# A change to a kernel

A Trainium2 kernel in raw Bass. Each change is traced through the code before it is run; then its result is given, and at the end why.

## The inputs

The reference program's inputs, by name, type and shape:

~~~text
x: float32 [2, 1024, 256]
ctx_1024: float32 [2, 77, 256]
fside_1x16xSxS2_0: float32 [1, 16, 1024, 77]
mask_Bx1x1xS2_ff0: float32 [2, 1, 1, 77]
L0_attn_Wq: float32 [256, 256]
L0_attn_Wk: float32 [256, 256]
L0_attn_Wv: float32 [256, 256]
L0_attn_Wff: float32 [256, 256]
L0_attn_bff: float32 [256]
L0_xattn_Wq: float32 [256, 1024]
L0_xattn_Wk: float32 [256, 1024]
L0_xattn_Wv: float32 [256, 1024]
L0_xattn_Wo: float32 [1024, 256]
L0_xattn_bo: float32 [256]
L0_ffn_ln_g: float32 [256]
L0_ffn_ln_b: float32 [256]
L0_ffn_attn_w: float32 [256, 256]
L0_ffn_attn_b: float32 [256]
L0_ffn_gate_w: float32 [256, 8]
L0_ffn_w1: float32 [8, 256, 1024]
L0_ffn_b1: float32 [8, 1024]
L0_ffn_w2: float32 [8, 1024, 256]
L0_ffn_b2: float32 [8, 256]
L0_ffn_next_w: float32 [256, 256]
L0_ffn_next_b: float32 [256]
L1_attn_adj_rows: int32 [32768]
L1_attn_adj_cols: int32 [32768]
L1_attn_adj_vals: float32 [32768]
L1_attn_wq: float32 [256, 64]
L1_attn_wk: float32 [256, 64]
L1_attn_wv_w: float32 [256, 256]
L1_attn_wv_b: float32 [256]
L1_attn_qkv_w: float32 [256, 1536]
L1_attn_out_w: float32 [512, 256]
L1_attn_out_b: float32 [256]
L1_attn_conv_w: float32 [8, 1, 33, 1]
L1_xattn_Wq: float32 [256, 1024]
L1_xattn_Wk: float32 [256, 1024]
L1_xattn_Wv: float32 [256, 1024]
L1_xattn_Wo: float32 [1024, 256]
L1_ffn_Wg: float32 [8, 256, 256]
L1_ffn_Wu: float32 [8, 256, 256]
L1_ffn_Wd: float32 [8, 256, 256]
L1_ffn_Wr: float32 [256, 8]
L1_ffn_temperature: float32 [1]
~~~

## The kernel

This version passes the check below. Parts that the changes do not touch are left out, as marked.

~~~python
import math
from contextlib import ExitStack
import numpy as np
import concourse.bass as bass
from concourse import mybir
F32 = mybir.dt.float32
F32R = mybir.dt.float32r
BF16 = mybir.dt.bfloat16
I32 = mybir.dt.int32
ALU = mybir.AluOpType
ACT = mybir.ActivationFunctionType
AX = mybir.AxisListType.X
# ... lines 13 to 27 left out
    def wait_ge(self, signal, n):
        self.wait_value(signal, signal.base + n * signal.step)
# ... lines 30 to 33 left out
    def step(self, ins, signal=None):
# ... lines 35 to 45 left out
        orders = [self.lasting() for _ in range(5)]
        self.pe, self.dve, self.act, self.pool, self.sp = [
            Engine(e, o) for e, o in zip((nc.tensor, nc.vector, nc.scalar, nc.gpsimd, nc.sync), orders)]
        self.orders = orders
# ... lines 50 to 86 left out
def mm(pe, o, l, r, first=True, last=True):
    return pe.e.matmul(o, l, r, start=first, stop=last, skip_group_check=True)
# ... lines 89 to 100 left out
def dma(q, o, i):
    return q.e.dma_start(raw(o), raw(i))
# ... lines 103 to 107 left out
class Edges:
# ... lines 109 to 169 left out
        ins = ts(v, self.PL[:, 2:3], self.PL[:, 0:1], 64.0, None, ALU.is_lt, None)
# ... lines 171 to 175 left out
        ins = ts(v, self.PL[:, 2:3], self.PL[:, 2:3], 2.0 ** 100, None, ALU.mult, None)
# ... lines 177 to 194 left out
        ins = ts(v, self.GP[:, 1:2], self.PL[:, 0:1], -log4, 95 * log4, ALU.mult, ALU.add)
# ... lines 196 to 242 left out
    def lot_dve(self, v, i):
        lot = slice(64 * i, 64 * i + 64)
# ... lines 245 to 290 left out
        ins = v.e.bn_stats(SA[:, i, 0:6], K.X[:, i, :])
    v.step(ins)
    for i in range(16):
        ins = v.e.bn_aggr(SA[:, i, 6:8], SA[:, i, 0:6])
# ... lines 295 to 302 left out
def stage_a(K, block):
    A, X, XT, ident, bank = K.A, K.X, K.XT, K.ident, K.bank
    pe, v, s, g, sp = K.pe, K.dve, K.act, K.pool, K.sp
# ... lines 306 to 315 left out
    HL = K.HL
# ... lines 317 to 321 left out
    WV = sb(c, "a_WV", [128, 2, 256])
# ... lines 323 to 334 left out
    m_in = [K.landing() for _ in range(2)]
# ... lines 336 to 344 left out
    ROOTS = (slice(0, 8), *(slice(t, t + 1) for t in range(8, 16)))
# ... lines 346 to 355 left out
        for kt in range(3):
# ... lines 357 to 359 left out
        for kt in range(3, 8):
# ... lines 361 to 376 left out
        for kt in range(8):
# ... lines 378 to 463 left out
    def tensor(_):
        free = {}
        def bank_free(bk):
            if bk in free:
                pe.wait_ge(*free[bk])
        for job in jobs:
            kind, *a = job
            bk = place.get(job)
            if kind == "xt":
                i, = a
                pe.wait_ge(ident_pool, 1)
                bank_free(bk)
# ... lines 476 to 478 left out
            elif kind == "prep":
                b, gi, half, which = a
                W = WP[which]
                src = slice(b * 1024 + half * 512, b * 1024 + half * 512 + 512)
                pe.wait_ge(wp_dve, which + 1)
                bank_free(bk)
# ... lines 485 to 488 left out
            elif kind == "prep_v":
                b, kt = a
                src = slice(b * 1024 + kt * 128, b * 1024 + kt * 128 + 128)
                pe.wait_ge(wv_in, 1)
                bank_free(bk)
# ... lines 494 to 497 left out
            elif kind == "ctx":
                b, = a
                pe.wait_ge(cx_in, 1)
                bank_free(bk)
# ... lines 502 to 505 left out
            elif kind == "edges":
                bank_free(bk)
                E.setup_pe(pe, ident[:, :], bank(bk))
                free[bk] = (E.vp_dve, 1)
            elif kind == "sums":
                bank_free(bk)
                E.sum_two_pe(pe, a[0], bank(bk))
                free[bk] = (E.part_act, a[0] + 1)
            elif kind == "s":
# ... lines 515 to 520 left out
                bank_free(bk)
                for e in range(2):
                    rows = slice(64 * e, 64 * e + 48)
                    ins = mm(pe, bank(bk + e), QS[k % 3][rows, cc, qh * 512 + qt * 128:qh * 512 + qt * 128 + 128],
                             KS[k % 3][rows, cc, 512 * kh:512 * kh + 512])
                ins.then_inc(*smax_pe.up())
                free[bk] = (smax_dve, nth[job])
            elif kind == "m":
                u, = a
                pe.wait_ge(mrow_dve, u + 1)
                bank_free(bk)
                pe.e.transpose(bank(bk)[0:16, 0:128], MM[:, :], ident[:, :]).then_inc(*mrow_pe.up())
                free[bk] = (mt_act, u + 1)
            elif kind == "st":
# ... lines 535 to 538 left out
                pe.wait_ge(m_in[u % 2], 2 * (u // 2 + 1))
                bank_free(bk)
                rows = slice(64 * e, 64 * e + 64)
                mm(pe, bank(bk), KS[k % 3][rows, cc, kt * 128:kt * 128 + 128],
                   QS[k % 3][rows, cc, qh * 512:qh * 512 + 512]).then_inc(*st_pe.up())
                free[bk] = (st_act, nth[job])
            elif kind == "pv":
# ... lines 546 to 549 left out
                if kt == 0:
                    bank_free(7)
# ... lines 552 to 557 left out
            elif job == ("scale", 15):
                pe.wait_ge(ou_act, 16)
                bank_free(bk)
# ... lines 561 to 563 left out
            elif kind == "out":
# ... lines 565 to 571 left out
                bank_free(bk)
# ... lines 573 to 576 left out
            elif kind == "turn":
                i, = a
                bank_free(bk)
# ... lines 580 to 582 left out
    def vector(_):
# ... lines 584 to 593 left out
        for job in jobs:
            kind, *a = job
            bk = place.get(job)
            if kind == "prep":
                b, gi, half, which = a
                H, L = HL[2 * which], HL[2 * which + 1]
                cols = slice(half * 512, half * 512 + 512)
# ... lines 601 to 603 left out
                tt(v, L[:, cols], bank(bk), H[:, cols].bitcast(F32), ALU.subtract).then_inc(*prep_dve.up())
# ... lines 605 to 630 left out
            elif kind == "scale" and a[0] == 15:
# ... lines 632 to 634 left out
                for h in range(2):
                    cols = slice(256 * h, 256 * h + 256)
                    ins = v.e.reciprocal(RB[1][:, cols], bank(bk)[:, cols])
                    v.step(ins, rb_dve)
                    tt(v, OT[:, 3, 512 + 256 * h:768 + 256 * h], OU[1][:, cols], RB[1][:, cols], ALU.mult).then_inc(
# ... lines 640 to 658 left out
    def stack(q, k, part):
# ... lines 660 to 664 left out
        S, parts = ((QS, (0, 1, 0)), (KS, (2, 2, 3)))[part % 2]
        e, r = divmod(part // 2, 3)
        rows = slice(64 * (k % 2) + 32 * e, 64 * (k % 2) + 32 * e + 32)
        dma(q, S[i][64 * e + 16 * r:64 * e + 16 * r + 16, :, :], HL[parts[r]][rows, :]).then_inc(*stack_in[i].up())
    def scalar(_):
        s.wait_ge(eps_pool, 1)
        for job in jobs:
# ... lines 672 to 681 left out
            elif kind == "prep":
                b, gi, half, which = a
                cols = slice(half * 512, half * 512 + 512)
# ... lines 685 to 687 left out
                s.e.copy(HL[2 * which][:, cols], bank(bk)).then_inc(*prep_act.up())
# ... lines 689 to 776 left out
    def sync(_):
# ... lines 778 to 791 left out
        for job in jobs:
# ... lines 793 to 816 left out
            elif kind == "m":
# ... lines 818 to 822 left out
                for e in range(2):
                    dma(sp, QS[(4 * b + g4) % 3][64 * e + 48:64 * e + 49, :, qh * 512:qh * 512 + 512],
                        mdram[u % 2][8 * e:8 * e + 8, :].rearrange("(o c t) q -> o c (t q)", o=1, c=2)).then_inc(
                        *m_in[u % 2].up())
# ... lines 827 to 860 left out
def stage_ctx(K, block, pre, scale, W, gate=None):
    A, X, XT, CT, bank = K.A, K.X, K.XT, K.CT, K.bank
    pe, v, s, g, sp = K.pe, K.dve, K.act, K.pool, K.sp
# ... lines 864 to 905 left out
    groups = [slice(0, 6), slice(6, 12), slice(12, 16)]
    thirds = [range(0, 3), range(3, 6), range(6, 8)]
    rows = [128] * 9 + [80]
# ... lines 909 to 998 left out
    def tensor(_):
        K.behind(pe)
        free = {}
        def bank_free(bk):
            for signal, n in free.get(bk, ()):
                pe.wait_ge(signal, n)
        for job in jobs:
            kind, *a = job
            bk = place.get(job)
            if kind in ("k", "vt"):
# ... lines 1009 to 1012 left out
                bank_free(bk)
# ... lines 1014 to 1019 left out
            elif kind == "wt":
                q, = a
                pe.wait_ge(W.wq_in, 2)
                bank_free(bk)
# ... lines 1024 to 1030 left out
            elif kind == "m":
# ... lines 1032 to 1035 left out
                for e in range(2):
                    bank_free(bk + e)
# ... lines 1038 to 1044 left out
            elif kind == "u":
# ... lines 1046 to 1048 left out
                for e in range(2):
                    bank_free(bk + e)
# ... lines 1051 to 1057 left out
            elif kind == "scores":
# ... lines 1059 to 1063 left out
                for bk, gr in enumerate(groups):
                    bank_free(bk)
# ... lines 1066 to 1071 left out
            elif kind in ("front", "lturn"):
                t, = a
                bank_free(7)
                gate.tensor(t, 7)
                free[7] = [(gate.xt_act, t + 1)]
            elif kind == "turn":
# ... lines 1078 to 1080 left out
                for q in range(3):
                    bk = 3 + q
                    bank_free(bk)
                    for j in range(4 if q < 2 else 2):
                        n = rows[4 * q + j]
# ... lines 1086 to 1089 left out
            elif kind == "out":
# ... lines 1091 to 1093 left out
                bank_free(6)
                for j in range(10):
                    ins = mm(pe, bank(6)[:, 0:256], PT[0:rows[j], i % 2, j, :], UO[i // 8][0:rows[j], j, :], j == 0, j == 9)
                ins.then_inc(*wo_pe.up())
                free[6] = [(y_dve, i + 1)]
            elif kind == "xt":
                i, = a
                bank_free(7)
# ... lines 1102 to 1119 left out
    def vector(_):
        K.behind(v)
        for job in jobs:
# ... lines 1123 to 1201 left out
            elif kind == "xt" and first:
                i, = a
                cols = slice(128 * i, 128 * i + 128)
                v.wait_ge(xt_act, i + 1)
                v.wait_ge(u_pe, 8)
                tt(v, K.fine[i // 8][:, :, 128 * (i % 8):128 * (i % 8) + 128], halves(bank(7)[:, 0:256]),
                   K.coarse[:, :, cols].bitcast(F32), ALU.subtract).then_inc(*xl_dve.up())
            elif kind == "norm":
                q, = a
                four = slice(4 * (q % 2), 4 * (q % 2) + 4)
# ... lines 1212 to 1216 left out
    def scalar(_):
        K.behind(s)
        for job in jobs:
# ... lines 1220 to 1283 left out
            elif kind == "root":
                q, = a
                four = slice(4 * (q % 2), 4 * (q % 2) + 4)
# ... lines 1287 to 1343 left out
def stage_c(K, block):
    A, X, XT, ident, bank = K.A, K.X, K.XT, K.ident, K.bank
    pe, v, s, g, sp = K.pe, K.dve, K.act, K.pool, K.sp
# ... lines 1347 to 1350 left out
    QH = [sb(c, f"c_QH{i}", [128, 512], F32R) for i in range(3)]
    QL = [sb(c, f"c_QL{i}", [128, 512], F32R) for i in range(3)]
    KH = [sb(c, f"c_KH{i}", [128, 1024], F32R) for i in range(2)]
    KL = [sb(c, f"c_KL{i}", [128, 1024], F32R) for i in range(2)]
    MR = [sb(c, f"c_MR{i}", [128, 512], F32R) for i in range(3)]
    ON = sb(c, "c_ON", [128, 128], F32R)
# ... lines 1357 to 1376 left out
    m_in = [K.landing() for _ in range(2)]
# ... lines 1378 to 1503 left out
            if t < 16:
                yield "out", t
                yield "send", 1
            if t < 17:
                yield "root", t - 8
                yield "norm", t - 1
            if t > 9:
                yield "turn", t - 2
    ROOTS = (slice(0, 8), *(slice(t, t + 1) for t in range(8, 16)))
    def turn_bank(t):
        return 7 if t < 8 else 6 + t % 2
    jobs = list(schedule())
    nth = numbered(jobs)
    def chained(w):
        return w + 1 - directs(w)
    def directs(w):
        return sum(map(direct, range(w + 1)))
    def added(t):
        w, n = divmod(t, 8)
        return (acc_dve, leads(w) + max(n, 1)) if n <= lead(w) else (acc_pool, 7 * w - leads(w) + n - lead(w))
    def tensor(_):
        K.behind(pe)
        free = {}
        def bank_free(bk):
            if bk in free:
                pe.wait_ge(*free[bk])
        def product(w, P, bk, src):
            b = P // 8
            pe.wait_ge(ws_dve, 2 * P + 2 - w)
            if b:
                pe.wait_ge(fine_in, 2 if P > 8 else 1)
            fine = WVF if P > 8 else WOF
            high, low = WS[w]
            parts = [(W, part, k) for k in range(2) for W, part in (
                (high, XH[k][:, src]), (low, XH[k][:, src]), (high, fine[:, k, src.start - 1024 * b:src.stop - 1024 * b]))]
            for q, (W, part, k) in enumerate(parts):
                ins = mm(pe, bank(bk), W[:, k, :], part, q == 0, q == 5)
            return ins
        for job in jobs:
            kind, *a = job
            if kind == "prep_k":
                P, half = a
                b, p = divmod(P, 8)
                bk = prep_bank(P, True)
                src = slice(b * 1024 + half * 512, b * 1024 + half * 512 + 512)
                bank_free(bk)
                product(1, P, bk, src).then_inc(*k_pe.up())
                free[bk] = (kl_dve, nth[job])
            elif kind == "prep_q":
                w, = a
                b, u = divmod(w, 16)
                p, qh = divmod(u, 2)
                bk = prep_bank(w // 2, False)
                src = slice(b * 1024 + qh * 512, b * 1024 + qh * 512 + 512)
                bank_free(bk)
                product(0, w // 2, bk, src).then_inc(*q_pe.up())
                free[bk] = (ql_dve, w + 1)
            elif kind == "s":
                w, j = a
                P = w // 2
                kh, qt = divmod(j, 4)
                pe.wait_ge(qh_act, w + 1)
                pe.wait_ge(kh_act, 2 * P + kh + 1)
                bank_free(0)
                for h in range(2):
                    rows = slice(64 * h, 64 * h + 64)
                    ins = mm(pe, bank(h), QH[w % 3][rows, qt * 128:qt * 128 + 128],
                             KH[P % 2][rows, 512 * kh:512 * kh + 512])
                ins.then_inc(*smax_pe.up())
                free[0] = (smax_dve, nth[job])
            elif kind == "m":
                w, = a
                pe.wait_ge(mrow_dve, w + 1)
                bank_free(7)
                pe.e.transpose(bank(7)[0:8, 0:128], MM[:, :], ident[:, :]).then_inc(*mrow_pe.up())
                free[7] = (mt_dve, w + 1)
            elif kind == "st":
                w, kt = a
                P, t = w // 2, 8 * w + kt
                bk = 2 + 2 * (t % 2)
# ... lines 1584 to 1598 stand in the diff
                w, kt = a
                b, u = divmod(w, 16)
                p, t = u // 2, 8 * w + kt
                pe.wait_ge(st_act, t + 2)
                pe.wait_ge(v_act, 8 * (b + 1))
                pe.wait_ge(v_dve, 8 * (b + 1))
                if kt == 0:
                    bank_free(6)
                for i in range(2):
                    for h in range(2):
                        ins = mm(pe, bank(6)[64 * h:64 * h + 64, :], VV[:, kt + i, 128 * p + 64 * h:128 * p + 64 * h + 64],
                                 PB[(t + i) % NP][:, h, :], kt + i == 0, kt + i == 7)
                ins.then_inc(*pv_pe.up())
                free[6] = (ou_act, w + 1)
            elif kind == "sum":
                w, = a
                pe.wait_ge(acc_dve, leads(w + 1))
                if lead(w) < 7:
                    pe.wait_ge(acc_pool, 7 * (w + 1) - leads(w + 1))
                bank_free(7)
                for h in range(2):
                    ins = mm(pe, bank(7)[64 * h:64 * h + 64, :], K.onesf[:, 0:64], AC[w % 2][:, h, :])
                ins.then_inc(*sum_pe.up())
                free[7] = (rb_dve, directs(w)) if direct(w) else (sr_act, chained(w))
            elif kind == "turn_x":
                b, kt = a
                bk = x_bank(b, kt)
                bank_free(bk)
                transposed(K, pe, X, 8 * b + kt, bk, xv_pe)
                free[bk] = (xv_act, nth[job])
            elif kind == "prep_v":
                b, kt = a
                xk = halves(K.LS[:, kt % 4, :])
                pe.wait_ge(xv_act, nth[job])
                for h in range(2):
                    bk = 2 + 2 * (kt % 2) + h
                    bank_free(bk)
                    mm(pe, bank(bk), xk[:, 0, :], W0.WV[:, 0, 512 * h:512 * h + 512], True, False)
                    mm(pe, bank(bk), xk[:, 1, :], W0.WV[:, 1, 512 * h:512 * h + 512], False, True).then_inc(*v_pe.up())
                    free[bk] = (v_dve if h else v_act, nth[job])
            elif kind == "out":
                t, = a
                bk = 2 + t % 4
                pe.wait_ge(ot_pool, 16 * (t // 8) + 15 + t % 8 // 4)
                pe.wait_ge(wo_in, 1)
                bank_free(bk)
                for p in range(8):
                    ins = mm(pe, bank(bk)[:, 0:256], OT[:, p, t % 8 * 128:t % 8 * 128 + 128], W0.WO[:, p, :], p == 0, p == 7)
                ins.then_inc(*wo_pe.up())
                free[bk] = (wo_dve, t + 1)
            elif kind == "turn":
                t, = a
                bk = turn_bank(t)
                bank_free(bk)
                pe.wait_ge(norm_done, t + 1)
                transposed(K, pe, X, t, bk, xt_pe)
                free[bk] = (xt_act, t + 1)
    def x_bank(b, kt):
        return (0 if b else 6) + kt % 2
    def prep_bank(P, key):
        return 7 if P or key else 6
    def weight(w, P, k):
        return (W0.WQ, W0.WK)[w][k][:, P % 8 * 128:P % 8 * 128 + 128]
    def vector(_):
        K.behind(v)
        for job in jobs:
            kind, *a = job
            if kind == "fine":
                P, w = a
                v.wait_ge(ws_act, 2 * P + 2 - w)
                for k in range(2):
                    ins = tt(v, WS[w][1][:, k, :], weight(w, P, k), WS[w][0][:, k, :].bitcast(F32), ALU.subtract)
                ins.then_inc(*ws_dve.up())
            elif kind == "prep_k":
                P, half = a
                cols = slice(half * 512, half * 512 + 512)
                v.wait_ge(kh_act, nth[job])
                tt(v, KL[P % 2][:, cols], bank(prep_bank(P, True)), KH[P % 2][:, cols].bitcast(F32), ALU.subtract).then_inc(*kl_dve.up())
            elif kind == "prep_q":
                w, = a
                v.wait_ge(qh_act, w + 1)
                tt(v, QL[w % 3][:, :], bank(prep_bank(w // 2, False)), QH[w % 3][:, :].bitcast(F32), ALU.subtract).then_inc(*ql_dve.up())
# ... lines 1681 to 1745 left out
    def scalar(_):
        K.behind(s)
        for job in jobs:
            kind, *a = job
            if kind == "coarse":
                P, w = a
                if P and w:
                    s.wait_ge(k_pe, 2 * P)
                elif P:
                    s.wait_ge(q_pe, 2 * P)
                if P % 8 == 1:
                    s.wait_ge(v_pe, 16 * (P // 8 + 1))
                for k in range(2):
                    ins = s.e.copy(WS[w][0][:, k, :], weight(w, P, k))
                ins.then_inc(*ws_act.up())
            elif kind == "prep_k":
                P, half = a
                cols = slice(half * 512, half * 512 + 512)
                s.wait_ge(k_pe, nth[job])
                if P > 1:
                    s.wait_ge(st_pe, 16 * (P - 1))
                s.e.copy(KH[P % 2][:, cols], bank(prep_bank(P, True))).then_inc(*kh_act.up())
            elif kind == "prep_q":
# ... lines 1769 to 1772 left out
                s.e.copy(QH[w % 3][:, :], bank(prep_bank(w // 2, False))).then_inc(*qh_act.up())
# ... lines 1774 to 1776 left out
                s.wait_ge(st_pe, t + 1)
                if t >= NP:
                    s.wait_ge(pv_pe, (t - NP) // 2 + 1)
                    s.wait_ge(*added(t - NP))
                s.e.activation(PB[t % NP][:, :, :].rearrange("p h n -> p (h n)"), bank(2 + 2 * (t % 2), 2), ACT.Exp,
                               scale=0.125).then_inc(*st_act.up())
            elif kind == "turn_ou":
                w, = a
                b, u = divmod(w, 16)
                p, qh = divmod(u, 2)
                s.wait_ge(pv_pe, 4 * (w + 1))
                if b:
                    s.wait_ge(wo_pe, 8)
                else:
                    s.wait_ge(K.fine_out, 1)
                s.e.copy(OT[:, p, qh * 512:qh * 512 + 512], bank(6)).then_inc(*ou_act.up())
            elif kind == "sum" and not direct(a[0]):
                w, = a
                s.wait_ge(sum_pe, w + 1)
                if chained(w) > 1:
                    s.wait_ge(s_out, 2 * (chained(w) - 1))
                s.e.copy(SR[:, :], bank(7)).then_inc(*sr_act.up())
            elif kind == "turn_x":
                b, kt = a
                s.wait_ge(xv_pe, nth[job])
                if kt < 4:
                    s.wait_ge(q_pe, 16 * b + 2)
                if nth[job] > 4:
                    s.wait_ge(v_pe, 2 * (nth[job] - 4))
                s.e.copy(halves(K.LS[:, kt % 4, :]), halves(bank(x_bank(b, kt))[:, 0:256])).then_inc(*xv_act.up())
            elif kind == "prep_v":
                b, kt = a
                s.wait_ge(v_pe, 2 * nth[job] - 1)
                if b:
                    s.wait_ge(pv_pe, 64)
                s.e.copy(VV[:, kt, 0:512], bank(2 + 2 * (kt % 2))).then_inc(*v_act.up())
            elif kind == "root":
                r, = a
                s.wait_ge(var_dve, r + 1)
                s.e.activation(K.SA[:, ROOTS[r], 9], K.SA[:, ROOTS[r], 7], ACT.Sqrt,
                               bias=K.epsc[:, 0:1]).then_inc(*sd_act.up())
            elif kind == "turn":
                t, = a
                s.wait_ge(xt_pe, t + 1)
                s.e.copy(XT[:, :, t * 128:t * 128 + 128], halves(bank(turn_bank(t))[:, 0:256])).then_inc(*xt_act.up())
    def gpsimd(_):
        K.behind(g)
        g.step(g.e.memset(ON[:, :].bitcast(F32), 1.0))
        for i in range(3):
            g.step(g.e.memset(MR[i][:, :].bitcast(F32), 0.0), fill_pool)
        for job in jobs:
            kind, *a = job
            if kind == "send":
                E.send(g, a[0])
            elif kind == "acc":
                w, kt = a
                t = 8 * w + kt
                g.wait_ge(st_act, t + 1)
                g.wait_ge(acc_dve, leads(w + 1))
                g.step(tt(g, AC[w % 2][:, :, :], AC[w % 2][:, :, :], PB[t % NP][:, :, :], ALU.add), acc_pool)
            elif kind == "scale":
                w, = a
                b, u = divmod(w, 16)
                p, qh = divmod(u, 2)
                ot = OT[:, p, qh * 512:qh * 512 + 512]
                if direct(w):
                    g.wait_ge(rb_dve, directs(w))
                else:
                    g.wait_ge(r_in, 2 * chained(w))
                g.wait_ge(ou_act, w + 1)
                g.step(tt(g, ot, ot, RB[w % 2][:, :], ALU.mult), ot_pool)
    def sync(_):
        K.behind(sp)
        for job in jobs:
            kind, *a = job
            if kind == "m":
                w, = a
                sp.wait_ge(mt_dve, w + 1)
                dma(sp, mdram[w % 2], MT[:, w % 2, :]).then_inc(*m_out[w % 2].up())
                sp.wait_ge(m_out[w % 2], w // 2 + 1)
# ... lines 1857 to 1864 stand in the diff
                n, = a
                if n == 3:
                    sp.wait_ge(q_pe, 32)
                    K.consts.load(sp, A)
                elif n == 1:
                    sp.wait_ge(q_pe, 18)
                    dma(sp, W0.WO, A["L0_xattn_Wo"].rearrange("(c p) n -> p c n", p=128)).then_inc(*wo_in.up())
                else:
                    sp.wait_ge(K.fine_out, 1)
                    if n:
                        sp.wait_ge(v_pe, 32)
                    else:
                        sp.wait_ge(q_pe, 16)
                    dma(sp, WVF if n else WOF, K.fdram).then_inc(*fine_in.up())
            elif kind == "spread":
                w, = a
                sp.wait_ge(sr_act, chained(w))
                for h in range(2):
                    dma(sp, sdram[h:h + 1, :], SR[64 * h:64 * h + 1, :]).then_inc(*s_out.up())
                sp.wait_ge(s_out, 2 * chained(w))
                if chained(w) > 1:
                    sp.wait_ge(rq_dve, chained(w) - 1)
                dma(sp, SQ[:, :], sdram.rearrange("h (p k) -> (h p) k", k=8)).then_inc(*s_in.up())
            elif kind == "recip":
                w, = a
                sp.wait_ge(rq_dve, chained(w))
                dma(sp, rdram, RQ[:, :]).then_inc(*r_out.up())
                sp.wait_ge(r_out, chained(w))
                if w > 1:
                    sp.wait_ge(ot_pool, w - 1)
                for h in range(2):
                    dma(sp, RB[w % 2][64 * h:64 * h + 64, :],
                        rdram[64 * h:64 * h + 64, :].rearrange("p k -> (p k)").rearrange("(o n) -> o n", o=1).broadcast_to(
                            [64, 512])).then_inc(*r_in.up())
    K.run(block, tensor, vector, scalar, gpsimd, sync)
    c.close()
def row(K, name, n=256):
    return K.A[name].rearrange("(o d) -> o d", o=1).broadcast_to([128, n])
class Consts:
    def __init__(self, K):
        self.CR = K.over("f_CR", "LS", 0, [84, 128], F32)
        self.AW = K.over("f_AW", "LS", 512, [128, 2, 256], F32)
        self.cr_in, self.aw_in = K.lasting(16), K.lasting(16)
    def load(self, sp, A):
        for place, name in ((slice(0, 64), "L0_ffn_b1"), (slice(64, 80), "L0_ffn_b2")):
            dma(sp, self.CR[place, :], A[name].rearrange("e (f p) -> (e f) p", p=128)).then_inc(*self.cr_in.up())
        for place, name in ((slice(80, 82), "L0_ffn_ln_g"), (slice(82, 84), "L0_ffn_ln_b")):
            dma(sp, self.CR[place, :], A[name].rearrange("(f p) -> f p", p=128)).then_inc(*self.cr_in.up())
        dma(sp, self.AW[:, :, :], A["L0_ffn_attn_w"].rearrange("(c p) n -> p c n", p=128)).then_inc(*self.aw_in.up())
def stage_f(K, block):
    A, X, XT, bank = K.A, K.X, K.XT, K.bank
    pe, v, s, g, sp = K.pe, K.dve, K.act, K.pool, K.sp
    c = ExitStack()
    sb = K.sb
    GT = sb(c, "f_GT", [128, 2, 2048])
    NW = sb(c, "f_NW", [128, 2, 256])
    AB = sb(c, "f_AB", [128, 256])
    NBB = sb(c, "f_NB", [128, 256])
    W1 = [sb(c, f"f_W1{i}", [128, 2, 1024]) for i in range(2)]
    W2 = [sb(c, f"f_W2{i}", [128, 8, 256]) for i in range(2)]
    HT = [sb(c, f"f_HT{i}", [128, 8, 256]) for i in range(2)]
    YT = [sb(c, f"f_YT{i}", [128, 2, 256]) for i in range(2)]
    TN = sb(c, "f_TN", [128, 4, 256])
    TM = sb(c, "f_TM", [128, 4, 256])
    CC = sb(c, "f_CC", [128, 84])
    CR, AW = K.consts.CR, K.consts.AW
    cr_in, aw_in = K.consts.cr_in, K.consts.aw_in
    rows_in, nw_in, ahead_in = [K.landing() for _ in range(3)]
    w1_in = [K.landing() for _ in range(2)]
    w2_in = [K.landing() for _ in range(2)]
    cc_pe, cc_dve, sd_act, n_dve, nt_pe, nt_act = K.signals(6)
    a_pe, a_dve, at_dve, gt_pe, gt_act = K.signals(5)
    h_pe, h_act, y_pe, y_dve, o_pe, o_dve, gelu_act, sum_dve = K.signals(8)
    var_dve, root_act, x_dve, xt_pe, xt_act, xl_dve = K.signals(6)
    gt_pair = [GT[:, k, :].rearrange("p (m t) -> p m t", m=2) for k in range(2)]
    SA = K.SA
    by_half = SA[:, :, :].rearrange("p (m e) n -> p m e n", m=2)
    tiles = [e + 8 * m for e in range(8) for m in range(2)]
    LATE = (slice(0, 6), slice(6, 8))
    def schedule():
# ... lines 1945 to 2204 left out
def stage_d(K, block, W1, tiles):
    A, X, XT, bank = K.A, K.X, K.XT, K.bank
    pe, v, s, g, sp = K.pe, K.dve, K.act, K.pool, K.sp
# ... lines 2208 to 2234 left out
    WQ, WK, WV, WO = tiles
# ... lines 2236 to 2344 left out
    def tensor(_):
        K.behind(pe)
        free = {}
        def bank_free(bk):
            for signal, n in free.get(bk, ()):
                pe.wait_ge(signal, n)
        def product(o, left, right, done):
            for p in range(4):
                for h in range(2):
                    rows = slice(64 * h, 64 * h + 64)
                    ins = mm(pe, o[rows, p, :], left[rows, p, :], right[rows, p, :])
            ins.then_inc(*done.up())
        for job in jobs:
            kind, *a = job
            bk = place.get(job)
            if bk is not None:
                bank_free(bk)
# ... lines 2362 to 2377 left out
            elif kind == "a2":
                pe.wait_ge(l_act, 2)
                for bp in range(8):
                    b, p = divmod(bp, 4)
                    for h in range(2):
                        rows = slice(64 * h, 64 * h + 64)
                        ins = mm(pe, bank(2)[rows, 64 * bp:64 * bp + 64], LL[0][rows, p, 64 * b:64 * b + 64],
                                 LL[1][rows, p, 64 * b:64 * b + 64])
# ... lines 2386 to 2464 left out
            elif kind == "s3":
                p, = a
                bank_free(bk + 1)
# ... lines 2468 to 2510 left out
            elif kind == "o":
# ... lines 2512 to 2515 left out
                for h in range(2):
                    rows = slice(64 * h, 64 * h + 64)
                    ins = mm(pe, o[rows, :], M["W2"][rows, p, :], A1T[rows, p, 512 * half:512 * half + 512], True, False)
# ... lines 2519 to 2567 left out
    def vector(_):
# ... lines 2569 to 2571 left out
        for h in range(2):
            rows = slice(64 * h, 64 * h + 64)
            v.e.tensor_copy(M["I4"][rows, :, :],
                            K.ident[rows, 64 * h:64 * h + 64].unsqueeze(1).broadcast_to([64, 4, 64])).then_inc(*i4_dve.up())
        for job in jobs:
# ... lines 2577 to 2582 left out
            elif kind == "l":
# ... lines 2584 to 2586 left out
                for h in range(2):
                    rows = slice(64 * h, 64 * h + 64)
                    ins = v.e.tensor_copy(LB[w][rows, :, 64 * h:64 * h + 64], LL[w][rows, :, 0:64])
# ... lines 2590 to 2784 left out
    def gpsimd(_):
# ... lines 2786 to 2789 left out
        for h in range(2):
            rows = slice(64 * h, 64 * h + 64)
            g.step(g.e.memset(BO[rows, 64 * h:64 * h + 64], 1.0), bo_pool)
# ... lines 2793 to 2815 left out
class Gate:
# ... lines 2817 to 2846 left out
    ROOTS = (slice(0, 4), slice(4, 16))
# ... lines 2848 to 2892 left out
class Experts:
    def __init__(self, K, tiles):
        WQ, WK, WV, WO = [t[:, :, :].rearrange("p a n -> p (a n)") for t in tiles]
# ... lines 2896 to 2915 left out
def stage_h(K, block, out):
    A, X, XT, SA, bank = K.A, K.X, K.XT, K.SA, K.bank
    pe, v, s, g, sp = K.pe, K.dve, K.act, K.pool, K.sp
# ... lines 2919 to 2926 left out
    HL = [sb(c, f"h_HL{i}", [128, 2, 512], F32R) for i in range(2)]
# ... lines 2928 to 3171 left out
def build(nc, A, out):
    with ExitStack() as ctx:
        K = Kernel(nc, ctx, A)
        PS = ctx.enter_context(nc.psum_tensor("PS", [128, 4096], F32))
        K.bank = lambda i, n=1: PS[:, 512 * i:512 * (i + n)]
# ... lines 3177 to 3189 left out
        K.HL = [K.sb(parts, f"a_{n}", [128, 1024], F32R) for n in ("QH", "QL", "KH", "KL")]
        QH, QL, KH, KL = [t[:, :].bitcast(F32) for t in K.HL]
        K.W0 = Weights(K, (QH, QL), (KH, KL))
        ectx = ExitStack()
        K.edges = Edges(K, ectx)
        with nc.Block() as block:
# ... lines 3196 to 3209 left out
            WQ, WK, WV = [K.sb(last, "g_" + n, [128, 2, 1024]) for n in ("WQ", "WK", "WV")]
            WO = K.sb(last, "g_WO", [128, 8, 256])
# ... lines 3212 to 3216 left out
            left, gate = stage_d(K, block, W1, (WQ, WK, WV, WO))
            stage_ctx(K, block, "g_", 1.0, W1, gate)
            left.close()
# ... lines 3220 to 3254 left out
~~~

## The check

Each version is built for the chip and then run in the instruction-level simulator with its race detector on. The run must end, and the outputs must be finite and agree with the reference within bounds. A version can fail by a data race, a semaphore race, a deadlock, NaN or inf, wrong values, a read of memory that it has not written, or a refusal by the build. The simulator fills memory that was never written with NaN and refuses most reads of bytes that still belong to an earlier tile. The race detector takes semaphore waits and drains, with what follows from them, as order. Queue order serves between TensorE's matmuls and transposes, except in the row-tile case below; on another engine it does not order a compute instruction's write after an earlier compute instruction's read, whatever the distance. It also counts as data races, when nothing orders them, two engines on one PSUM bank and 32-partition quadrant, reads included; two matmuls from different row tiles of one tiling mode into one bank and quadrant; and two Pool instructions in which different Q7 cores both read or both write the same 16 partitions, the cores being counted from each operand's start partition. A wait on an engine's compute instruction covers its earlier compute instructions. Most reads of SBUF or PSUM bytes last written under another tensor's name are refused, padding included.

## Change 1, to the kernel above

~~~diff
--- before.py
+++ after.py
@@ -1584,15 +1584,19 @@
                 cols = slice(kt * 128, kt * 128 + 128)
                 pe.wait_ge(ql_dve, w + 1)
                 pe.wait_ge(kl_dve, 2 * P + kt // 4 + 1)
-                bank_free(bk)
-                bank_free(bk + 1)
+                if kt % 2 == 0:
+                    pe.wait_ge(m_in[w % 2], 4 * (w // 2 + 1))
+                    for step_bank in range(2, 6):
+                        bank_free(step_bank)
+                    for h in range(2):
+                        for i in range(2):
+                            rows = slice(64 * h + 32 * i, 64 * h + 32 * i + 32)
+                            mm(pe, bank(2 + 2 * i + h), ON[rows, :], MR[w % 3][rows, :], True, False)
                 for i, (left, right) in enumerate(((KH[P % 2][:, cols], QH[w % 3]), (KH[P % 2][:, cols], QL[w % 3]),
-                                                   (KL[P % 2][:, cols], QH[w % 3]), (ON[:, :], MR[w % 3]))):
-                    if i == 3:
-                        pe.wait_ge(m_in[w % 2], 2 * (w // 2 + 1))
+                                                   (KL[P % 2][:, cols], QH[w % 3]))):
                     for h in range(2):
                         rows = slice(64 * h, 64 * h + 64)
-                        ins = mm(pe, bank(bk + h), left[rows, :], right[rows, :], i == 0, i == 3)
+                        ins = mm(pe, bank(bk + h), left[rows, :], right[rows, :], False, i == 2)
                 ins.then_inc(*st_pe.up())
                 free[bk] = free[bk + 1] = (st_act, t + 1)
             elif kind == "pv":
@@ -1857,8 +1861,9 @@
                 sp.wait_ge(fill_pool, 3)
                 if w > 2:
                     sp.wait_ge(st_pe, 8 * (w - 2))
-                for h in range(2):
-                    dma(sp, MR[w % 3][64 * h:64 * h + 1, :],
+                for r in range(4):
+                    h = r // 2
+                    dma(sp, MR[w % 3][32 * r:32 * r + 1, :],
                         mdram[w % 2][4 * h:4 * h + 4, :].rearrange("j q -> (j q)").rearrange("(o n) -> o n", o=1)).then_inc(
                         *m_in[w % 2].up())
             elif kind == "fetch":
~~~

### Trace

1. The diff, hunk by hunk.
 - `tensor`, kind "st": both `bank_free` calls become, on even `kt` only, a wait on `m_in[w % 2]` for `4 * (w // 2 + 1)`, `bank_free` on banks 2 to 5, and four bias matmuls of 32 rows into banks 2 to 5 with first=True, last=False.
 - The product list loses `(ON, MR)` and the wait at i == 3. The three products run with first=False, last at i == 2.
 - `sync`, kind "m": two DMAs into MR rows 0 and 64 become four into rows 0, 32, 64, 96. Each still increments `m_in[w % 2]`.

2. Does each bias land in the bank of the right head and step? `rows` starts at 64h + 32i and the bank is 2 + 2i + h: (0,0) rows 0-31 to bank 2, (0,1) rows 32-63 to bank 4, (1,0) rows 64-95 to bank 3, (1,1) rows 96-127 to bank 5. Since t = 8w + kt, t % 2 equals kt % 2, so even steps have bk = 2 and odd steps bk = 4, with head h at bk + h. Banks 2 and 4 belong to head 0, banks 3 and 5 to head 1. The DMA row 32r has h = r // 2, so rows 0 and 32 hold head 0 (mdram rows 0-3) and rows 64 and 96 head 1. The map agrees.

3. What does a bias matmul sum? `ON` is memset to 1.0 over [128, 128]. Each MR is memset to 0.0 over [128, 512], and the DMAs touch only one row of each 32. Each 32-row contraction therefore gives exactly the one loaded row, as the 64-row one did before. Rows 32 and 96, formerly zero, now hold data, but no remaining matmul spans 64 rows of MR in the printed code, so nothing is counted twice.

4. Are the fills ordered? Pool's memsets of ON and MR come first, the MR ones stepping `fill_pool`. SP waits `fill_pool, 3` before the DMAs, and PE waits for `m_in`, which those DMAs raise. The ON memset is earlier on Pool and is covered by the same wait.

5. Semaphore counts. Four DMAs per window, windows of equal parity sharing one signal: w=0 waits 4, w=1 waits 4 on the other, w=2 waits 8, w=16 waits 36, w=31 waits 64. The counts are full totals, as the Trainium skill requires of a DMA semaphore. Could increments of w+2 meet the wait of w? SP starts the loads of w+2 after `mt_dve, w + 3`, behind PE's "m" transpose for w+2. The first "st" of w holds its wait at kt = 0 both before and after the change, so the relation between transpose w+2 and that wait is unaltered. The job order itself is left out.

6. Overwriting MR. For w > 2 SP waits `st_pe, 8 * (w - 2)`, so windows up to w-3 have finished; for w=3 that is 8, all of window 0, the last user of MR[0]. The bias for an odd step is read earlier than before, and that step's `st_pe` follows it. This holds.

7. Operand rules. Start partitions 0, 32, 64 and 96 with 32 rows are the row-tile positions that the Trainium skill's tensor engine page names, with 4× row packing at K=32 measured. Output is 128 partitions by 512 fp32, one bank. The dtype stays F32R. Legal by the page.

8. Row tiles against each other. The four bias matmuls are different row tiles of one mode, but go to four different banks, so none share a bank and quadrant. The products are 64-row tiles: head 0 into bk, head 1 into bk + 1, again apart. Bias then product in one bank: bank 2 gets rows 0-31, then 0-63; bank 4 gets rows 32-63, then 0-63; bank 5 rows 96-127, then 64-127. These are of different modes and overlap in array rows, so they are not two disjoint row tiles of one mode, and queue order serves.

9. Accumulation bits. The Trainium skill's PSUM page says that first_mm clears the whole bank on the written quadrants and sets the bits of the written columns. Each bias covers all 512 columns and four quadrants, so later matmuls with first=False add. At step t=0: bias fills banks 2-5, products add into 2 and 3. At t=1 products add into 4 and 5, whose bits still stand. The addends are the same, only the order differs, which fp32 tolerates.

10. Odd steps no longer call `bank_free`. At t=1 banks 4 and 5 were freed at t=0. At t=9 (w=1, kt=1) the t=8 step had waited `free[4] = (st_act, 8)`, the exp of t=7. Exp of t=8 reads banks 2 and 3 while PE writes 4 and 5; bank-disjoint. At t=255 the wait was made at t=254 for st_act 254. No read collides.

11. Can another job take bank 4 or 5 between an even and an odd step? "s" uses 0 and 1, "m" and "sum" 7, "pv" 6, preps 6 and 7. "prep_v" and "out" use 2 to 5. An "out" between st(w, 0) and st(w, 1) with t % 4 of 2 or 3 would overwrite the bias, and the odd step would not wait for its copy. The batch-0 outs must precede `turn_ou` of w=16, whose copy waits `wo_pe, 8`, so they may lie within window 16. Their place in `schedule` is left out, so no printed line puts one inside a pair; this stays an open risk. The printed tail "out" with t < 16 sits with the norms and turns.

12. Deadlock from the earlier wait? Even t waits st_act t, exp of t-1, whose st_pe is already issued. That exp may wait `pv_pe, (t - 1 - NP) // 2 + 1` and `added(t - 1 - NP)`. For t=8 with NP of 8 or more there is no such wait. Formerly the same exp was needed one step later, at t+1, so a loop through it needs a PE job that this exp waits for, directly or through `added`, such as the pv of t-1-NP, to be listed exactly between the steps. NP and that order are left out; a lag that long is not shown. The `m_in` wait merely moves ahead of three products within st(w, 0), and its DMAs depend on the earlier "m" job and on older windows' `st_pe`.

13. Weighing. Values, counts, bits and row tiles close on printed lines. The riskiest new access is the bias parked in banks 4 and 5 across the even step; `bank_free(step_bank)` over 2 to 5 closes it against the exp, and only an unseen "out" or "prep_v" inside a pair could break it, as a bank race or wrong values. A deadlock ranks below that. The forecast is a pass, with that reservation.

Verdict before the run: it passes the check (chance of passing: 64 in 100).

### Result

The version passed the check. It also gave the right result on a Trainium2 chip.

## Why change 1 passed

A near version failed with a data race:

~~~text
PsumBankConflict: PSUM bank conflict (core 0): DVE READ(PS) and the earlier PE WRITE(PS) both use PSUM bank 5, partitions 0-31, and nothing orders them: the earlier instruction is PE instruction #4570 and engine DVE is only synchronized with PE instructions through #4554.
Prior Instruction I-11156 :  PE Matmult out=[dt.float32@PS_set+2560:[[4096, 128], [1, 512]]] in=[dt.float32r@c_QH1_set+32768:[[512, 64], [1, 512]], dt.float32r@c_KL0_set+65664:[[1024, 64], [1, 128]]] start_tensor_calc=False stop_tensor_calc=True tile_size=(64, 128) tile_position=(64, 0)  update:S[s34]++1
[cut]
~~~

From that version to this one:

~~~diff
--- before.py
+++ after.py
@@ -1587,5 +1587,5 @@
                 if kt % 2 == 0:
                     pe.wait_ge(m_in[w % 2], 4 * (w // 2 + 1))
-                    for step_bank in (2, 4):
+                    for step_bank in range(2, 6):
                         bank_free(step_bank)
                     for h in range(2):
~~~

The change moves every wait on banks 2 to 5 to the even step. There the bias matmuls write all four banks, and the odd step's products follow with no wait of their own on a bank; only the `ql_dve` and `kl_dve` waits remain there. The place most easily broken is the set of banks waited for.

After an "st" job the two banks of a step share one entry, `free[bk] = free[bk + 1] = (st_act, t + 1)`, so waiting on 2 and 4 would serve against the exp. Other jobs leave different entries. "prep_v" sets `free[bk] = (v_dve if h else v_act, nth[job])`, so banks 3 and 5 end with a Vector reader. "out" frees each of its banks `2 + t % 4` by its own `wo_dve` count.

The near version freed only `(2, 4)`. Its message names a PE write at `PS_set+2560`, which is bank 5, from a KL0 by QH1 product in row tile (64, 0). The KL0 offset, 65664 = 64 × 1024 + 128, makes it kt = 1. DVE's read of bank 5 is unordered with it. The message does not name the DVE instruction; it is likely the drain of a "prep_v" second half or of an "out". `for step_bank in range(2, 6)` makes PE wait for that reader first. The message supplies the deciding rule: two engines on one bank and quadrant need an order. The Trainium skill's PSUM page says the same.

The trace in hindsight. The forecast was right. Step 13 decided it, naming `bank_free(step_bank)` over banks 2 to 5, but it credited the line only "against the exp". The near version's fault is a DVE reader of bank 5, whereas the exp reads on ACT. That banks 3 and 5 can carry other entries than 2 and 4 was not worked out, although step 11 saw that "prep_v" and "out" use these banks. 

Steps 11 and 12 rested on left-out lines: the job order and NP. For the simulated run, the pass settles the doubt about an "out" or "prep_v" inside a pair and the doubt about a deadlock. The chip's right result is separate evidence.

To carry over. When several per-step PSUM waits are merged into one earlier wait, list for each bank written every job that can leave its last reader there; two banks that share a signal after one job may have different readers after another.
